# A change to a kernel

A Trainium2 kernel in raw Bass. Each change is traced through the code before it is run; then its result is given, and at the end why.

## The inputs

The reference program's inputs, by name, type and shape:

~~~text
x: float32 [32, 256, 128]
adj: float32 [32, 256, 256]
L0_gnn_epsilon: float32 []
L0_gnn_W1: float32 [128, 512]
L0_gnn_b1: float32 [512]
L0_gnn_rms_weight: float32 [512]
L0_gnn_W2: float32 [512, 128]
L0_gnn_b2: float32 [128]
L0_ffn_W_gat: float32 [128, 16]
L0_ffn_att_src: float32 [4, 4]
L0_ffn_att_dst: float32 [4, 4]
L0_ffn_b_gat: float32 [16]
L0_ffn_ln_gamma: float32 [16]
L0_ffn_ln_beta: float32 [16]
L0_ffn_W1: float32 [4, 128, 256]
L0_ffn_b1: float32 [4, 256]
L0_ffn_W2: float32 [4, 256, 128]
L0_ffn_b2: float32 [4, 128]
L0_ffn_edge_index: int32 [2, 524288]
~~~

## The kernel

This version passes the check below. Parts that the changes do not touch are left out, as marked.

~~~python
from contextlib import ExitStack
import concourse.bass as bass
from concourse import mybir
P = 128
GRAPHS, NODES, D = 32, 256, 128
H = 512
M = GRAPHS * NODES
TILES = M // P
EXPERTS, HEADS, F = 4, 4, 256
HK = HEADS * EXPERTS
EDGES = 524288
ECOLS = EDGES // P
ETILES = ECOLS + TILES
QUARTER = ECOLS // 4
ROW = 2 * HEADS + HK
OWN = M // P
SEG, KEEP1, REAL1, GROUP2, KEEP2, SENT = 128, 56, 24, 4, 56, 320
CELL = 16
BKEYS = P * CELL
SEG_B, KEEP_B1, GROUP_B2, KEEP_B2, OWNED = 128, 40, 4, 104, 384
CHUNKS = OWNED // P
BATCH = 16
K_REAL, K_FAR = 2048, 1 << 23
SEND = 10
PART = 80
FARCOLS = (ECOLS // SEG) * KEEP1
FB = 14
GATHER = 16
ACC = HEADS + HK
LN_EPS, RMS_EPS = 1e-5, 1e-6
LOW = -1e30
HC = H // P
FC = EXPERTS * F // P
GROUP, PAIR = 2 * P, 2
ARENA = 8 * OWNED * 2 + OWNED * ROW + 12 * OWNED
GROUPS = M // GROUP
KEPT = GROUPS // 4
EO = EXPERTS * D
BLOCK, SLOTS = 3, 4
BLOCKS = (GROUPS - KEPT) // BLOCK
VECTOR_BLOCKS = BLOCKS - 1
def build(nc, x, adj, eps, W1, b1, rms_w, W2, b2, W_gat, att_src, att_dst, b_gat, ln_g, ln_b,
          We1, be1, We2, be2, edges, out):
    fp32, i32, bf16 = mybir.dt.float32, mybir.dt.int32, mybir.dt.bfloat16
    ALU, ACT, AX = mybir.AluOpType, mybir.ActivationFunctionType, mybir.AxisListType
    ctx = ExitStack()
    with ctx:
        def sb(name, shape, dt=fp32):
            return ctx.enter_context(nc.sbuf_tensor("sb_" + name, shape, dt))
        def pb(name, shape, dt=fp32):
            return ctx.enter_context(nc.psum_tensor("ps_" + name, shape, dt))
        def sem(name):
            return ctx.enter_context(nc.semaphore(name))
        table = nc.dram_tensor("table", [M + 1, ROW], fp32, kind="Internal").ap()
        state = nc.dram_tensor("state", [M + 1, ROW], fp32, kind="Internal").ap()
        ident = sb("ident", [P, P])
        ones = sb("ones", [P, P])
        lower = sb("lower", [P, P])
        epsI = sb("epsI", [P, 4 * P])
        eps_c = sb("eps_c", [P, 1])
        w1 = sb("w1", [P, H])
        b1_c = sb("b1_c", [P, HC])
        rms_c = sb("rms_c", [P, HC])
        w2 = sb("w2", [P, HC, D])
        b2_r = sb("b2_r", [1, D])
        wcat = sb("wcat", [P, ROW])
        watt = sb("watt", [P, 2, HK])
        att_r = sb("att_r", [P, 2, HK])
        bgat_r = sb("bgat_r", [P, HK])
        lng_r = sb("lng_r", [P, HK])
        lnb_r = sb("lnb_r", [P, HK])
        we1 = sb("we1", [P, EXPERTS, F])
        be1_c = sb("be1_c", [P, FC])
        we2 = sb("we2", [P, FC, D])
        be2_r = sb("be2_r", [P, EO])
        xs = sb("xs", [P, TILES, D])
        x2nT = sb("x2nT", [P, M])
        outputs = nc.dram_tensor("outputs", [(GROUPS - KEPT) * P, PAIR * EO], fp32, kind="Internal").ap()
        bkeys = nc.dram_tensor("bkeys", [P * BKEYS, 1], i32, kind="Internal").ap()
        arena = sb("arena", [P, ARENA])
        def region(at):
            def take(shape, dt=fp32):
                n = 1
                for k in shape:
                    n *= k
                words = n if dt in (fp32, i32) else (n + 1) // 2
                t = arena[:, take.at:take.at + words]
                take.at += words
                assert take.at <= ARENA, take.at
                t = t if dt == fp32 else t.bitcast(dt)
                letters = "abcd"[:len(shape)]
                if len(shape) > 1:
                    t = t.rearrange(f"p ({' '.join(letters)}) -> p {' '.join(letters)}",
                                    **{c: k for c, k in zip(letters[1:], shape[1:])})
                return t
            take.at = at
            return take
        src = x2nT[:, 0:ECOLS].bitcast(i32)
        dst = x2nT[:, ECOLS:2 * ECOLS].bitcast(i32)
        take = region(0)
        sent = take([SENT])
        where = take([SENT], i32)
        adjs = take([2, 2, NODES])
        shared = take.at
        work = take([3, QUARTER])
        valid = take([4, QUARTER])
        real1 = take([ECOLS // SEG, REAL1])
        lev2 = take([ECOLS // SEG // GROUP2, KEEP2])
        rank_w = take([5, SENT])
        keys_at = 8 * OWNED * 2 + OWNED + OWNED * ROW - ECOLS
        assert take.at <= keys_at
        keys = region(keys_at)([ECOLS // SEG, SEG])
        take = region(shared)
        xn = take([2, 2, D])
        adjT = take([2, 2, NODES])
        aggT = take([2, NODES])
        sq = take([2, HC, NODES])
        rb = take([NODES])
        uu = take([2, HC, NODES])
        assert take.at <= keys_at
        take = region(keys_at + ECOLS)
        ss = take([2, HC, NODES])
        x2n = take([2, 2, D])
        x2nTc = take([2, NODES])
        tb = take([2, 2, ROW])
        take = region(0)
        terms = take([8, OWNED])
        ow = take([2, HEADS, OWNED])
        assert 2 * CHUNKS * 16 * OWN <= take.at
        own = take([OWNED])
        rows = take([OWNED, ROW])
        assert take.at == keys_at + ECOLS
        idxT = take([OWNED], i32)
        dloT = take([OWNED], bf16)
        take.at += OWNED // 2
        parts_at = take.at
        bi = take([OWNED], i32)
        bw = take([8, OWNED])
        def parts_in(at):
            return region(at)([CHUNKS, BATCH, 3, ROW], bf16)
        part_words = CHUNKS * BATCH * 3 * ROW // 2
        parts = [parts_in(parts_at), parts_in(parts_at + part_words), parts_in(8 * OWNED)]
        hot_over_terms = region(0)([CHUNKS, OWN, BATCH], bf16)
        take = region(0)
        bk = take([BKEYS])
        blev1 = take([BKEYS // SEG_B, KEEP_B1])
        blev2 = take([BKEYS // SEG_B // GROUP_B2 * KEEP_B2 + OWN])
        take = region(0)
        srcs = take([ETILES], i32)
        dsts = take([ETILES], i32)
        take = region(0)
        hh = [take([FC, GROUP]) for _ in range(2)]
        eo = take([2, PAIR, EO])
        assert take.at <= 2 * 8 * OWNED
        eo_back = region(ARENA - SLOTS * BLOCK * PAIR * EO)([SLOTS, BLOCK * PAIR, EO])
        eo_kept = x2nT[:, :].rearrange("p (t c) -> p t c", c=EO)
        iota_lo = sb("iota_lo", [P, P, FB], bf16)
        far_lo = sb("far_lo", [P, FARCOLS], bf16)
        far_hi = sb("far_hi", [P, FARCOLS], bf16)
        iota_own = sb("iota_own", [P, OWN])
        bzeros = sb("bzeros", [P, 256], i32)
        self_keys = sb("self_keys", [P, OWN], i32)
        place0 = sb("place0", [P, 1])
        far = sb("far", [P, TILES])
        valid_n = sb("valid_n", [P, 4])
        count = sb("count", [P, 4])
        last_node = sb("last_node", [P, ROW])
        stage_k = sb("stage_k", [P, 2, SEND], i32)
        stage_w = sb("stage_w", [P, 2, SEND], i32)
        stage_i = sb("stage_i", [P, 2, GATHER], i32)
        stage_r = sb("stage_r", [P, 2, GATHER, ROW])
        redo = sb("redo", [P, 1], i32)
        mark = sb("mark", [P, 1])
        st = sb("st", [P, 2, 6])
        mv = sb("mv", [P, 2, 2, 2])
        var = sb("var", [P, 6])
        root = sb("root", [P, 6])
        nhalf = sb("nhalf", [P, 6])
        newt = sb("newt", [P, 6])
        st2 = sb("st2", [P, 2, 6])
        mv2 = sb("mv2", [P, 2, 2, 2])
        idx = sb("idx", [P, 2], i32)
        zrow = sb("zrow", [P, ROW])
        st0 = sb("st0", [P, ROW])
        dstf = sb("dstf", [P, 1])
        srow = sb("srow", [P, ROW])
        drow = sb("drow", [P, ROW])
        strow = sb("strow", [P, ROW])
        newrow = sb("newrow", [P, ROW])
        small = sb("small", [P, 8, HEADS])
        vals = sb("vals", [P, ACC])
        lead = sb("lead", [P, 4])
        sidx = sb("sidx", [P, 1], i32)
        late = sb("late", [P, 2 * TILES * (ROW + HK)])
        agg = late[:, 0:TILES * ROW].rearrange("p (t c) -> p t c", c=ROW)
        odd = late[0:OWN, TILES * ROW:2 * TILES * ROW].rearrange("p (t c) -> p t c", c=ROW)
        gf = late[:, 2 * TILES * ROW:TILES * (2 * ROW + HK)].rearrange("p (t c) -> p t c", c=HK)
        gw = late[:, TILES * (2 * ROW + HK):].rearrange("p (t c) -> p t c", c=HK)
        lev1 = late[:, 0:FARCOLS].rearrange("p (g n) -> p g n", n=KEEP1)
        counted = late[:, 2 * FARCOLS:2 * FARCOLS + QUARTER]
        far_i = late[:, FARCOLS:2 * FARCOLS].bitcast(i32)
        half_block = P * FB // 2
        hot_lo = [late[:, k * half_block:(k + 1) * half_block].bitcast(bf16).rearrange("p (n c) -> p n c", c=FB) for k in range(2)]
        hot_hi = [late[:, (4 + k) * half_block // 2:(5 + k) * half_block // 2].bitcast(bf16).rearrange("p (n c) -> p n c", c=FB)
                  for k in range(2)]
        hot = [late[:, 2 * TILES * ROW:2 * TILES * ROW + CHUNKS * OWN * BATCH // 2].bitcast(bf16)
               .rearrange("p (c n b) -> p c n b", c=CHUNKS, b=BATCH), hot_over_terms]
        iota_batch = w1[:, 0:OWN * BATCH // 2].bitcast(bf16).rearrange("p (n b) -> p n b", b=BATCH)
        scratch = gf.rearrange("p t c -> p (t c)")
        eq, pen = scratch[:, 0:P], scratch[:, P:2 * P]
        masked = scratch[:, 2 * P:(2 + HEADS) * P].rearrange("p (h n) -> p h n", h=HEADS)
        a_dst = sb("a_dst", [P, TILES, HEADS])
        far_e = sb("far_e", [P, TILES, HEADS])
        gs = sb("gs", [P, 5, TILES])
        sc = sb("sc", [P, TILES, EXPERTS])
        gates = sb("gates", [P, TILES, EXPERTS])
        ps_four = pb("four", [P, 4, 512])
        bank_T = ps_four[:, 0, :]
        bank_A = ps_four[:, 1, :]
        bank_O = ps_four[:, 2, :]
        bank_S = ps_four[:, 3, :]
        ps_H = pb("H", [P, 2, HC, NODES])
        ps_T = bank_T[:, :].rearrange("p (m n) -> p m n", m=2)
        ps_A, ps_Q = bank_A[:, 0:NODES], bank_A[:, NODES:NODES + 2]
        ps_O = bank_O[:, 0:2 * D].rearrange("p (u d) -> p u d", u=2)
        ps_B = bank_O[:, 2 * D:2 * D + 2 * ROW]
        ps_F = bank_O[:, 0:TILES]
        ps_R, ps_X = bank_S[:, 0:NODES], bank_S[:, NODES:2 * NODES]
        halfH = [ps_H[:, k, 2 * j:2 * j + 2, :].rearrange("p a b -> p (a b)") for k in range(2) for j in range(2)]
        sums = [ps_H[:, :, :, :].rearrange("p a b n -> p (a b n)").rearrange("p (g w) -> p g w", g=4), ps_four[:, :, :]]
        banks = [bank_T[:, :], bank_A[:, :]] + halfH + [bank_O[:, :], bank_S[:, :]]
        names = ["valid_ready", "valid_counted", "prep", "sorted_", "sent_ready", "bzero", "iotas", "hot_built",
                 "hot_used", "far_added", "merge_in", "merge_exp", "bk_loaded", "own_prep", "own_ready",
                 "idx_in_psum", "idx_done", "far_taken", "last_loaded", "terms_in_psum", "terms_ready",
                 "exp_in", "exp_done", "back_ready", "back_in_psum", "weights_back", "maxima_back", "vals_made",
                 "hots_built", "hi_ready", "rem_ready", "mid_ready", "lo_ready", "agg_in_psum", "agg_out",
                 "odd_moved", "diff_ready", "total_in_psum", "redo_ready", "staged_k", "staged_i", "rows_moved",
                 "bk_clear", "xn_ready", "adjT_in_psum", "adjT_ready", "aggT_in_psum", "aggT_ready", "h_in_psum",
                 "sq_ready", "ss_in_psum", "u_ready", "s_ready", "o_in_psum", "x1_ready", "x2n_ready",
                 "x2nT_in_psum", "x2nT_ready", "tb_in_psum", "tb_ready", "weights", "const_a", "wcat_ready",
                 "state_init", "pool_const", "edges_loaded", "edges_ready", "sorted_over", "idx_ready", "dstf_ready",
                 "eq_ready", "as_in_psum", "mnew_ready", "ee_ready", "vals_ready", "sum_in_psum", "newrow_ready",
                 "setup_chain", "edge_chain", "gate_chain", "comb_chain", "ln1_stats", "ln1_mv", "ln2_stats",
                 "ln2_mv", "ms_ready", "newton", "root_ready", "rb_in_psum", "rb_ready", "gate_newton", "agg_in",
                 "gates_e", "gates_exp", "gates_ready", "hh_in_psum", "hh_ready", "eo_in_psum", "eo_used",
                 "combined", "others_combined", "sum_chain", "gated", "iota_done", "zero_done"]
        s = {n: sem(n) for n in names}
        x_loaded = [sem(f"x_loaded{p}") for p in range(2)]
        adj_loaded = [sem(f"adj_loaded{p}") for p in range(2)]
        scattered = [sem(f"scattered{p}") for p in range(2)]
        gathered = [sem(f"gathered{p}") for p in range(2)]
        tb_stored = [sem(f"tb_stored{p}") for p in range(2)]
        src_in, dst_in, state_in, row_stored = ([sem(f"{n}{p}") for p in range(2)]
                                                for n in ("src_in", "dst_in", "state_in", "row_stored"))
        out_stored = [sem(f"out_stored{p}") for p in range(2)]
        eo_stored = [sem(f"eo_stored{p}") for p in range(2)]
        quarter_loaded = [sem(f"quarter_loaded{k}") for k in range(4)]
        eo_loaded = [sem(f"eo_loaded{k}") for k in range(SLOTS)]
        x_t = x.rearrange("g (u q) d -> g q u d", q=P)
        adj_t = adj.rearrange("g (u q) m -> g q u m", q=P)
        out_t = out.rearrange("g (u q) d -> g q u d", q=P)
        out_g = outputs.rearrange("(g p) c -> g p c", p=P)
        out_b = outputs.rearrange("(b g p) c -> b p g c", g=BLOCK, p=P)
        tab_t = table[0:M, :].rearrange("(g u q) c -> g q u c", u=2, q=P)
        FIRST, LOOP_FROM, LOOP_TO, END = -2, 6, GRAPHS - 2, GRAPHS + 5
        def piped(eng, step):
            for i in range(FIRST, LOOP_FROM):
                step(i, i % 2)
            with eng.Fori(LOOP_FROM // 2, LOOP_TO // 2) as j:
                step(2 * j, 0)
                step(2 * j + 1, 1)
            for i in range(LOOP_TO, END):
                step(i, i % 2)
        def on(i, lag):
            return not isinstance(i, int) or 0 <= i - lag < GRAPHS
        def some(eng, semaphore, value, most=GRAPHS):
            if not isinstance(value, int):
                eng.wait_ge(semaphore, value)
            elif value > 0:
                eng.wait_ge(semaphore, value if most is None else min(value, most))
        def alone(eng):
            eng.wait_ge(s["pool_const"], 2)
        def half(i, p):
            return (i - p) // 2 if isinstance(i, int) else (i - p) >> 1
        def batch_rows(k):
            return rows.rearrange("p (c n) v -> p c n v", c=CHUNKS)[:, :, k * BATCH:(k + 1) * BATCH, :]
        others = [(eo_kept[:, t, :], TILES - PAIR * KEPT + t, None) for t in range(PAIR * KEPT)]
        for b in range(VECTOR_BLOCKS, BLOCKS):
# ... lines 289 to 291 left out
        def _(sp):
# ... lines 293 to 313 left out
            ):
                with nc.allow_non_contiguous_dma(reason="small constants"):
                    sp.dma_start(to, of).then_inc(s["weights"], 16)
                n += 1
            assert n == 16
            sp.wait_ge(s["bk_clear"], 1)
            for k in range(8):
                sp.dma_start(bkeys.rearrange("(p c) one -> p (c one)", p=P)[:, k * 256:(k + 1) * 256], bzeros[:, :]).then_inc(s["bzero"], 16)
            def step(i, p):
                q = 1 - p
                if on(i, -2):
                    some(sp, x_loaded[p], 16 * half(i + 2, p), None)
                    sp.dma_start(xs[:, bass.ds(2 * (i + 2), 2), :], x_t[bass.ds(i + 2, 1), :, :, :][0]).then_inc(x_loaded[p], 16)
                if on(i, -1):
                    some(sp, s["adjT_in_psum"], i)
                    sp.dma_start(adjs[:, q, :, :], adj_t[bass.ds(i + 1, 1), :, :, :][0]).then_inc(adj_loaded[q], 16)
                if on(i, 5):
                    sp.wait_ge(s["tb_ready"], i - 4)
                    sp.dma_start(tab_t[bass.ds(i - 5, 1), :, :, :][0], tb[:, q, :, :]).then_inc(tb_stored[q], 16)
# ... lines 333 to 341 left out
            def ostore(g, p):
                sp.wait_ge(s["eo_used"], PAIR * g + PAIR)
                sp.dma_start(out_g[bass.ds(g, 1), :, :][0], eo[:, p, :, :].rearrange("p k c -> p (k c)")).then_inc(eo_stored[p], 16)
# ... lines 345 to 347 left out
            sp.wait_ge(s["agg_out"], 8)
            sp.dma_start(agg[OWN:P, :, :], odd[:, :, :]).then_inc(s["odd_moved"], 16)
            sp.wait_ge(s["redo_ready"], 1)
            again = sp.value_load(redo[0:1, 0:1], min_val=0, max_val=1)
            with sp.If(again > 0):
                sp.wait_ge(s["sorted_over"], 1)
                sp.dma_start(srcs[:, 0:ECOLS], edges[0, :].rearrange("(p c) -> p c", p=P)).then_inc(s["edges_loaded"], 16)
                sp.dma_start(dsts[:, 0:ECOLS], edges[1, :].rearrange("(p c) -> p c", p=P)).then_inc(s["edges_loaded"], 16)
# ... lines 356 to 361 left out
                sp.dma_start(agg[:, :, :], state[0:M, :].rearrange("(t q) c -> q t c", q=P)).then_inc(s["agg_in"], 16)
            def rstore(g, n, signal):
                sp.dma_start(out_t[bass.ds(g, n), :, :, :].rearrange("g q u d -> q g u d"),
                             xs[:, bass.ds(PAIR * g, PAIR * n), :].rearrange("q (g u) d -> q g u d", g=n)).then_inc(signal, 16)
            for b in range(VECTOR_BLOCKS):
                sp.wait_ge(s["combined"], b + 1)
# ... lines 368 to 383 left out
        def _(pool):
# ... lines 385 to 395 left out
            pool.iota(iota_lo[:, :, :], pattern=[[1, P], [0, FB]], base=0, channel_multiplier=0, allow_small_or_imprecise_dtypes=True).then_inc(s["iotas"], 1)
            pool.iota(iota_own[:, :], pattern=[[1, OWN]], base=0, channel_multiplier=0, allow_small_or_imprecise_dtypes=True).then_inc(s["iotas"], 1)
            pool.iota(place0[:, :], pattern=[[0, 1]], base=0, channel_multiplier=CELL, allow_small_or_imprecise_dtypes=True).then_inc(s["iotas"], 1)
            pool.iota(self_keys[:, :], pattern=[[1 << 13, OWN]], base=(K_REAL << 13) + M - 1, channel_multiplier=OWN << 13).then_inc(s["iotas"], 1)
            last_place = pool.to_reg(P * BKEYS - 1)
            pool.wait_ge(s["bzero"], 8 * 16)
            def send(j, p, n):
                pool.wait_ge(s["sent_ready"], (n >> 2) + 1)
                if not isinstance(n, int):
                    pool.wait_ge(scattered[p], 16 * SEND * n)
                pool.tensor_copy(stage_k[:, p, :], sent.bitcast(i32)[:, bass.ds(j * SEND, SEND)]).then_inc(s["staged_k"], 1)
                pool.tensor_copy(stage_w[:, p, :], where[:, bass.ds(j * SEND, SEND)]).then_inc(s["staged_k"], 1)
                both = pool.to_reg(2 * j + 2)
                alone(pool)
                pool.wait_ge(s["staged_k"], both)
                for c in range(SEND):
                    pool.indirect_dma_start(bkeys, bass.IndirectOffsetOnAxis(ap=stage_w[:, p, c:c + 1], axis=0), stage_k[:, p, c:c + 1], None,
                                            bounds_check=last_place, oob_is_err=False).then_inc(scattered[p], 16)
# ... lines 414 to 421 left out
            def fetch(j, p, n):
                pool.wait_ge(s["idx_done"], (n >> 2) + 1)
                pool.tensor_copy(stage_i[:, p, :], idxT[:, bass.ds(j * GATHER, GATHER)]).then_inc(s["staged_i"], 1)
                one = pool.to_reg(j + 1)
                alone(pool)
                pool.wait_ge(s["staged_i"], one)
                for c in range(GATHER):
                    pool.indirect_dma_start(stage_r[:, p, c, :], None, table[0:M, :], bass.IndirectOffsetOnAxis(ap=stage_i[:, p, c:c + 1], axis=0),
                                            bounds_check=last_source, oob_is_err=False).then_inc(gathered[p], 16)
            def move(j, p, n):
                pool.wait_ge(gathered[p], 16 * GATHER * (n + 1))
                pool.tensor_copy(rows[:, bass.ds(j * GATHER, GATHER), :], stage_r[:, p, :, :]).then_inc(s["rows_moved"], 1)
                pool.wait_ge(s["rows_moved"], j + 1)
            fetch(0, 0, 0)
            fetch(1, 1, 0)
            BEFORE_KEYS = (OWNED * ROW - ECOLS) // (ROW * GATHER) // 2
            assert (2 * BEFORE_KEYS - 2) * GATHER * ROW <= OWNED * ROW - ECOLS
            for first, past in ((1, BEFORE_KEYS), (BEFORE_KEYS, OWNED // GATHER // 2)):
                if first > 1:
# ... lines 441 to 450 left out
            with pool.If(again > 0):
                pool.wait_ge(s["sorted_over"], 1)
                pool.iota(srcs[:, ECOLS:ETILES], pattern=[[P, TILES]], base=0, channel_multiplier=1).then_inc(s["iota_done"], 1)
                pool.iota(dsts[:, ECOLS:ETILES], pattern=[[P, TILES]], base=0, channel_multiplier=1).then_inc(s["iota_done"], 1)
                pool.wait_ge(s["state_init"], 16 * (TILES + 2))
                last_row = pool.to_reg(M)
                def gather(rows, source, column, signal):
                    pool.indirect_dma_start(rows[:, :], None, source, bass.IndirectOffsetOnAxis(ap=idx[:, column:column + 1], axis=0),
                                            bounds_check=last_row, oob_is_err=False).then_inc(signal, 16)
                def edge_tile(t, p):
                    done, indices = pool.to_reg(t + 1), pool.to_reg(2 * t + 2)
                    alone(pool)
                    pool.wait_ge(s["idx_ready"], indices)
                    gather(srow, table, 0, src_in[p])
                    gather(drow, table, 1, dst_in[p])
                    gather(strow, state, 1, state_in[p])
                    alone(pool)
                    pool.wait_ge(s["newrow_ready"], done)
                    pool.indirect_dma_start(state, bass.IndirectOffsetOnAxis(ap=sidx[:, 0:1], axis=0), newrow[:, :], None,
                                            bounds_check=last_row, oob_is_err=False).then_inc(row_stored[p], 16)
# ... lines 471 to 483 left out
        def _(pe):
# ... lines 485 to 553 left out
            piped(pe, step)
            for c in range(CHUNKS):
                pe.wait_ge(s["own_ready"], c + 1)
                for k in range(2):
                    last = nc.tensor.transpose(halfH[c][:, k * P:(k + 1) * P], bw[:, k, c * P:(c + 1) * P], ident[:, :])
                last.then_inc(s["idx_in_psum"], 1)
            obank = [bank_T[:, :], bank_A[:, :]]
            pe.wait_ge(s["idx_done"], CHUNKS)
            def experts(g, p, outs):
                def counts(b):
                    pe.wait_ge(s["hot_built"], 4 * g + b + 1)
                    for c in range(FB):
                        last = nc.tensor.matmul(ps_F, hot_lo[b % 2][:, :, c], hot_hi[b % 2][:, :, c],
                                                start=(isinstance(g, int) and g + b + c == 0),
                                                stop=(isinstance(g, int) and g == GROUPS - 1 and b == 3 and c == FB - 1))
                    last.then_inc(s["hot_used"], 1)
# ... lines 570 to 603 left out
            pe.wait_ge(s["rows_moved"], OWNED // GATHER)
            pe.wait_ge(s["idx_done"], CHUNKS)
            for n in range(2 * HEADS):
                for c in range(CHUNKS):
                    last = nc.tensor.transpose(banks[n % 8][:, c * P:(c + 1) * P], rows[:, c * P:(c + 1) * P, n], ident[:, :])
                last.then_inc(s["terms_in_psum"], 1)
            for k in range(2 * HEADS):
# ... lines 611 to 613 left out
                wt = terms[:, (k + HEADS) % (2 * HEADS), :]
                for c in range(CHUNKS):
                    last = nc.tensor.transpose(banks[k][:, c * P:(c + 1) * P], wt[:, c * P:(c + 1) * P], ident[:, :])
                last.then_inc(s["back_in_psum"], 1)
            for k in range(P // BATCH):
# ... lines 619 to 622 left out
                for b in range(BATCH):
                    at = b % 4 * 3 * ROW
                    for c in range(CHUNKS):
                        last = nc.tensor.matmul(sums[k % 2][0:OWN, b // 4, at:at + 3 * ROW], hot[k % 2][:, c, :, b],
                                                parts[k % 3][:, c, b, :, :].rearrange("p s v -> p (s v)"),
                                                start=(c == 0), stop=(c == CHUNKS - 1))
                last.then_inc(s["agg_in_psum"], 1)
            again = pe.value_load(redo[0:1, 0:1], min_val=0, max_val=1)
            with pe.If(again > 0):
                def edge_tile(t, p, j):
                    pe.wait_ge(s["dstf_ready"], t + 1)
                    pe.wait_ge(src_in[p], 16 * j + 16)
                    nc.tensor.matmul(bank_T[:, 0:P], dstf[:, 0:1].to_broadcast([P, P]), ident[:, :], start=True, stop=True)
                    for h in range(HEADS):
                        last = nc.tensor.matmul(halfH[0][:, h * P:(h + 1) * P], srow[:, h:h + 1].to_broadcast([P, P]),
                                                ident[:, :], start=True, stop=True)
                    last.then_inc(s["as_in_psum"], 1)
                    pe.wait_ge(s["vals_ready"], t + 1)
                    nc.tensor.matmul(bank_S[:, 0:ACC], eq[:, :], vals[:, :], start=True, stop=True).then_inc(s["sum_in_psum"], 1)
# ... lines 642 to 683 left out
            def experts(g, p):
                some(act, s["eo_in_psum"], 2 * g - 2, None)
                for e in range(EXPERTS):
                    act.wait_ge(s["hh_in_psum"], 4 * g + e + 1)
                    for c in range(2):
                        last = nc.scalar.activation(hh[p][:, 2 * e + c, :], halfH[e][:, c * GROUP:(c + 1) * GROUP], ACT.Gelu,
                                                    bias=be1_c[:, 2 * e + c:2 * e + c + 1])
                    last.then_inc(s["hh_ready"], 1)
# ... lines 692 to 708 left out
            def hi(k):
                if k >= 3:
                    act.wait_ge(s["agg_in_psum"], k - 2)
                nc.scalar.activation(parts[k % 3][:, :, :, 0, :], batch_rows(k), ACT.Identity).then_inc(s["hi_ready"], 1)
# ... lines 713 to 742 left out
        def _(dve):
            V = nc.vector
            prep_n = [0]
            def plink(ins):
                prep_n[0] += 1
                ins.then_inc(s["prep"], 1)
                dve.wait_ge(s["prep"], prep_n[0])
# ... lines 750 to 765 left out
            def top(sources, outs, passes):
                for n in range(passes):
                    marks = []
                    for x_, o in zip(sources, outs):
                        V.max(o[:, 8 * n:8 * n + 8], x_).then_inc(s["sorted_"], 1)
                        sorts[0] += 1
                        marks.append(sorts[0])
                    for x_, o, mark in zip(sources, outs, marks):
                        dve.wait_ge(s["sorted_"], mark)
                        V.match_replace(x_, o[:, 8 * n:8 * n + 8], x_, 0.0).then_inc(s["sorted_"], 1)
                        sorts[0] += 1
                    dve.wait_ge(s["sorted_"], sorts[0])
            def take_keys(first, past):
                for g in range(0, ECOLS // SEG, 4):
                    top([keys[:, g + u, :] for u in range(4)], [lev1[:, g + u, first:past] for u in range(4)], (past - first) // 8)
            take_keys(0, REAL1)
            first_real = 2.0 ** -125
            assert K_REAL << 13 == 1 << 24
            plink(V.scalar_tensor_tensor(real1, lev1[:, :, 0:REAL1], first_real, lev1[:, :, 0:REAL1], ALU.is_ge, ALU.mult))
            for g in range(0, 8, 4):
# ... lines 786 to 790 left out
            for k in range(SENT // PART):
                first, past = k * PART, (k + 1) * PART
                at, new = slice(first, past), slice(max(first, 1), past)
                top([lev2.rearrange("p a b -> p (a b)")], [sent[:, at]], PART // 8)
                plink(V.tensor_scalar(where[:, at], sent[:, at].bitcast(i32), 19, None, ALU.logical_shift_right))
                plink(V.tensor_scalar(owner[:, at], where[:, at], -float(K_REAL // OWN), None, ALU.add))
                V.tensor_scalar(bad[:, at], owner[:, at], 0.0, float(1 << 22), ALU.is_lt, ALU.mult)
                plink(V.tensor_tensor(same[:, new], owner[:, new], owner[:, new.start - 1:past - 1], ALU.is_equal))
# ... lines 799 to 805 left out
            def link1(ins):
                setup[0] += 1
                ins.then_inc(s["setup_chain"], 1)
                dve.wait_ge(s["setup_chain"], setup[0])
# ... lines 810 to 819 left out
            def link(name, value, ins):
                ins.then_inc(s[name], 1)
                dve.wait_ge(s[name], value)
            def mean_var(k, n, src, stats, mvs):
                for u in range(2):
                    last = V.bn_stats(stats[:, u, :], src[u])
                last.then_inc(s[f"{k}_stats"], 1)
                alone(dve)
                dve.wait_ge(s[f"{k}_stats"], n)
                for u in range(2):
                    last = V.bn_aggr(mvs[:, u, :], stats[:, u, :])
                last.then_inc(s[f"{k}_mv"], 1)
            def rsqrt(name, v, y, w, scratch, count, fillers=()):
                n, fillers = [0], list(fillers)
                def chain(ins):
                    n[0] += 1
                    ins.then_inc(s[name], 1)
                    if fillers:
                        fillers.pop(0)()
                    dve.wait_ge(s[name], count * NEWTON_LINKS + n[0])
# ... lines 840 to 842 left out
                for it in range(3):
# ... lines 844 to 846 left out
                    if it < 2:
                        chain(last)
                assert n[0] == NEWTON_LINKS and not fillers
                return last
            NEWTON_LINKS = 10
            def tiles(g):
                return [xs[:, bass.ds(2 * g + u, 1), :].squeeze(1) for u in range(2)]
# ... lines 854 to 874 left out
                    def table_out():
                        dve.wait_ge(s["tb_in_psum"], i - 4)
                        some(dve, tb_stored[q], 16 * half(i - 5, q), None)
                        V.tensor_copy(tb[:, q, :, :], ps_B.rearrange("p (u c) -> p u c", u=2)).then_inc(s["tb_ready"], 1)
                    fillers.append(table_out)
                if on(i, -2):
                    def load_stats():
                        alone(dve)
                        dve.wait_ge(x_loaded[p], 16 * half(i + 2, p) + 16)
                        V.bn_stats(st[:, 0, :], tiles(i + 2)[0])
                    def aggregate():
                        alone(dve)
                        dve.wait_ge(s["ln1_stats"], i + 3)
                        V.bn_aggr(mv[:, p, 0, :], st[:, 0, :])
# ... lines 889 to 930 left out
            def slink(ins):
                own_n[0] += 1
                ins.then_inc(s["own_prep"], 1)
                dve.wait_ge(s["own_prep"], own_n[0])
# ... lines 935 to 939 left out
            top([blev1[:, GROUP_B2 * u:GROUP_B2 * (u + 1), :].rearrange("p a b -> p (a b)") for u in range(4)],
                [blev2[:, u * KEEP_B2:(u + 1) * KEEP_B2] for u in range(4)], KEEP_B2 // 8)
            slink(V.tensor_copy(blev2[:, 4 * KEEP_B2:4 * KEEP_B2 + OWN], self_keys[:, :].bitcast(fp32)))
            index, dlo, self_, nself, empty, lastw, nlast, tmp = (bw[:, k, :] for k in range(8))
            for c in range(CHUNKS):
                at = slice(c * P, (c + 1) * P)
                top([blev2], [own[:, at]], P // 8)
# ... lines 947 to 950 left out
                slink(V.tensor_scalar(self_[:, at], index[:, at].bitcast(i32), float(M - 1), None, ALU.is_equal))
                V.tensor_scalar(bi[:, at], bi[:, at], OWN - 1, None, ALU.bitwise_and)
                slink(V.tensor_tensor(tmp[:, at], tmp[:, at], self_[:, at], ALU.mult))
                V.tensor_copy(dlo[:, at], bi[:, at])
# ... lines 955 to 968 left out
            plink(V.tensor_copy(far_lo[:, :], far_i))
            plink(V.tensor_scalar(far_i, k1, 7, None, ALU.logical_shift_right))
            plink(V.tensor_scalar(far_hi[:, :], far_i, -float(K_FAR >> 7), None, ALU.add))
            obank = [bank_T[:, :], bank_A[:, :]]
            def hot_block(b, k):
                if not isinstance(b, int) or b < FARCOLS // FB:
                    some(dve, s["hot_used"], b - 1, None)
                    V.tensor_tensor(hot_lo[k], far_lo[:, bass.ds(b * FB, FB)].unsqueeze(1).to_broadcast([P, P, FB]),
                                    iota_lo[:, :, :], ALU.is_equal)
                    V.tensor_tensor(hot_hi[k], far_hi[:, bass.ds(b * FB, FB)].unsqueeze(1).to_broadcast([P, OWN, FB]),
                                    iota_lo[:, 0:OWN, :], ALU.is_equal).then_inc(s["hot_built"], 1)
            def hots(g):
                for k in range(PAIR):
                    hot_block(4 * g + 2 * k + 2, 0)
                    if not isinstance(g, int) or g > 0:
                        eout(g - 1, k)
                    hot_block(4 * g + 2 * k + 3, 1)
            def eout(g, k):
                dve.wait_ge(s["eo_in_psum"], PAIR * g + k + 1)
                V.tensor_tensor(eout.to(g, k), obank[k], be2_r[:, :], ALU.add).then_inc(s["eo_used"], 1)
            def in_buffer(p):
                return lambda g, k: eo[:, p, k, :]
            def kept(g, k):
                return eo_kept[:, bass.ds(PAIR * (g - GROUPS + KEPT) + k, 1), :].squeeze(1)
            hot_block(0, 0)
            hot_block(1, 1)
            hots(0)
            eout.to = in_buffer(0)
            hots(1)
            eout.to = in_buffer(1)
            hots(2)
            with dve.Fori(1, (GROUPS - KEPT) // 2) as j:
                for p in range(2):
                    dve.wait_ge(eo_stored[p], 16 * j)
                    eout.to = in_buffer(p)
                    hots(2 * j + p + 1)
            eout.to = kept
            with dve.Fori((GROUPS - KEPT) // 2, GROUPS // 2 - 1) as j:
                hots(2 * j + 1)
                hots(2 * j + 2)
            hots(GROUPS - 1)
            eout(GROUPS - 1, 0)
            eout(GROUPS - 1, 1)
            dve.wait_ge(s["hot_used"], 4 * GROUPS)
            V.tensor_copy(far[:, :], ps_F).then_inc(s["far_added"], 1)
            dve.wait_ge(s["far_added"], 1)
            dve.wait_ge(s["valid_counted"], 4)
            V.reduce_sum(count[:, 1:2], valid_n[:, :], AX.X)
            slink(V.reduce_sum(count[:, 2:3], far[:, :], AX.X))
            slink(V.tensor_tensor(count[:, 3:4], count[:, 0:1], count[:, 1:2], ALU.add))
            slink(V.tensor_tensor(count[:, 3:4], count[:, 3:4], count[:, 2:3], ALU.subtract))
            V.tensor_scalar(count[:, 3:4], count[:, 3:4], float(OWN - OWNED), None, ALU.add).then_inc(s["diff_ready"], 1)
            dve.wait_ge(s["total_in_psum"], 1)
            V.tensor_scalar(redo[:, :], bank_S[:, 0:1], 0.5, None, ALU.is_gt).then_inc(s["redo_ready"], 1)
            far_s, far_h = last_node[:, 0:HEADS], last_node[:, 2 * HEADS:ROW]
            NH = [P, TILES, HEADS]
            dve.wait_ge(s["last_loaded"], 32)
            slink(V.tensor_tensor(far_e[:, :, :], a_dst[:, :, :], far_s.unsqueeze(1).to_broadcast(NH), ALU.add))
            slink(V.scalar_tensor_tensor(far_e[:, :, :], far_e[:, :, :], 0.2, far_e[:, :, :], ALU.mult, ALU.max))
            slink(V.tensor_scalar(gs[:, 0, :], far[:, :], 0.5, None, ALU.is_lt))
            slink(V.tensor_scalar(gs[:, 0, :], gs[:, 0, :], LOW, None, ALU.mult))
            slink(V.tensor_tensor(far_e[:, :, :], far_e[:, :, :], gs[:, 0, :].unsqueeze(2).to_broadcast(NH), ALU.add))
            slink(V.tensor_scalar(empty, empty, LOW, None, ALU.mult))
            slink(V.tensor_scalar(tmp, self_, LOW, None, ALU.mult))
            for p in range(2):
                dve.wait_ge(eo_stored[p], 16 * (GROUPS - KEPT) // 2)
            def hots_of(k):
                for c in range(CHUNKS):
                    last = V.tensor_tensor(hot[k % 2][:, c, :, :],
                                           dloT[:, c * P + BATCH * k:c * P + BATCH * (k + 1)].unsqueeze(1).to_broadcast([P, OWN, BATCH]),
                                           iota_batch, ALU.is_equal)
                last.then_inc(s["hots_built"], 1)
            slink(V.tensor_copy(iota_batch, iota_own[:, :].unsqueeze(2).to_broadcast([P, OWN, BATCH])))
            hots_of(0)
            SH = [P, HEADS, OWNED]
            def each(m):
                return m.unsqueeze(1).to_broadcast(SH)
            a_s, a_d = terms[:, 0:HEADS, :], terms[:, HEADS:2 * HEADS, :]
            w0, w1_ = (ow[:, k, :, :] for k in range(2))
            dve.wait_ge(s["terms_ready"], 8)
            slink(V.tensor_tensor(a_d, a_d, each(self_), ALU.mult))
            for h in range(HEADS):
                V.tensor_tensor_scan(w0[:, h, :], nself, a_d[:, h, :], 0.0, ALU.mult, ALU.add)
            slink(V.tensor_tensor(a_s, a_s, each(empty), ALU.add))
            for h in range(HEADS):
                last = V.tensor_tensor_scan(a_d[:, h, :], tmp, a_s[:, h, :], LOW, ALU.add, ALU.max)
            slink(last)
            slink(V.tensor_tensor(a_d, a_d, each(lastw), ALU.mult))
            for h in range(HEADS):
                last = V.tensor_tensor_scan(w1_[:, h, ::-1], nlast[:, ::-1], a_d[:, h, ::-1], 0.0, ALU.mult, ALU.add)
            slink(V.tensor_tensor(a_s, a_s, w0, ALU.add))
            slink(V.tensor_tensor(w1_, w1_, w0, ALU.add))
            slink(V.scalar_tensor_tensor(a_s, a_s, 0.2, a_s, ALU.mult, ALU.max))
            slink(V.scalar_tensor_tensor(w1_, w1_, 0.2, w1_, ALU.mult, ALU.max))
            V.tensor_tensor(a_s, a_s, w1_, ALU.subtract).then_inc(s["exp_in"], 1)
            V.tensor_tensor(a_d, w1_, each(self_), ALU.mult).then_inc(s["back_ready"], 1)
            for h in range(HEADS):
                at = slice(2 * HEADS + h * EXPERTS, 2 * HEADS + (h + 1) * EXPERTS)
                dve.wait_ge(s["weights_back"], h + 1)
                last = V.tensor_tensor(rows[:, :, at], rows[:, :, at],
                                       rows[:, :, HEADS + h].unsqueeze(2).to_broadcast([P, OWNED, EXPERTS]), ALU.mult)
            last.then_inc(s["vals_made"], 1)
            def remainder(k):
                dve.wait_ge(s["hi_ready"], k + 1)
                V.tensor_tensor(batch_rows(k), batch_rows(k), parts[k % 3][:, :, :, 0, :], ALU.subtract).then_inc(s["rem_ready"], 1)
            def lowest(k):
                dve.wait_ge(s["mid_ready"], k + 1)
                V.tensor_tensor(parts[k % 3][:, :, :, 2, :], batch_rows(k), parts[k % 3][:, :, :, 1, :], ALU.subtract).then_inc(s["lo_ready"], 1)
            def take_bank(k):
                dve.wait_ge(s["agg_in_psum"], k + 1)
                by_part = sums[k % 2][0:OWN, :, 0:4 * 3 * ROW].rearrange("p g (t u s v) -> p g t u s v", u=2, s=3, v=ROW)
                tiles_ = slice(BATCH // 2 * k, BATCH // 2 * (k + 1))
                outs = [m[0:OWN, tiles_, :].rearrange("p (g t) v -> p g t v", g=4) for m in (agg, odd)]
                for u, o in enumerate(outs):
                    last = V.reduce_sum(o, by_part[:, :, :, u, :, :].rearrange("p g t s v -> p g t v s"), AX.X)
                last.then_inc(s["agg_out"], 1)
            dve.wait_ge(s["maxima_back"], HEADS)
            hots_of(1)
            remainder(0)
            for k in range(P // BATCH):
                if k + 1 < P // BATCH:
                    remainder(k + 1)
                lowest(k)
                if k >= 1:
                    take_bank(k - 1)
                    if k + 1 < P // BATCH:
                        hots_of(k + 1)
            take_bank(P // BATCH - 1)
            dve.wait_ge(s["odd_moved"], 16)
            dve.wait_ge(s["agg_out"], 8)
            old_m, den_n, acc_n = agg[:, :, 0:HEADS], agg[:, :, HEADS:2 * HEADS], agg[:, :, 2 * HEADS:ROW]
            slink(V.tensor_tensor(a_dst[:, :, :], old_m, far_e[:, :, :], ALU.max))
            V.tensor_tensor(old_m, old_m, a_dst[:, :, :], ALU.subtract)
            V.tensor_tensor(far_e[:, :, :], far_e[:, :, :], a_dst[:, :, :], ALU.subtract).then_inc(s["merge_in"], 1)
            dve.wait_ge(s["merge_exp"], 1)
            V.tensor_tensor(den_n, den_n, old_m, ALU.mult)
            slink(V.tensor_tensor(far_e[:, :, :], far_e[:, :, :], far[:, :].unsqueeze(2).to_broadcast(NH), ALU.mult))
            for h in range(HEADS):
                at = slice(h * EXPERTS, (h + 1) * EXPERTS)
                V.tensor_tensor(acc_n[:, :, at], acc_n[:, :, at], old_m[:, :, h].unsqueeze(2).to_broadcast([P, TILES, EXPERTS]), ALU.mult)
                last = V.tensor_tensor(gf[:, :, at], far_e[:, :, h].unsqueeze(2).to_broadcast([P, TILES, EXPERTS]),
                                       far_h[:, at].unsqueeze(1).to_broadcast([P, TILES, EXPERTS]), ALU.mult)
            slink(last)
            slink(V.tensor_tensor(den_n, den_n, far_e[:, :, :], ALU.add))
            slink(V.tensor_tensor(acc_n, acc_n, gf[:, :, :], ALU.add))
            dve.wait_ge(s["redo_ready"], 1)
            again = dve.value_load(redo[0:1, 0:1], min_val=0, max_val=1)
            with dve.If(again > 0):
                V.memset(mark[:, :], 0.0).then_inc(s["sorted_over"], 1)
                dve.wait_ge(s["edges_loaded"], 32)
                V.tensor_scalar(srcs[:, 0:ECOLS], srcs[:, 0:ECOLS], M - 1, None, ALU.min).then_inc(s["edges_ready"], 1)
                V.tensor_scalar(dsts[:, 0:ECOLS], dsts[:, 0:ECOLS], M, None, ALU.min).then_inc(s["edges_ready"], 1)
                dve.wait_ge(s["edges_ready"], 2)
                dve.wait_ge(s["iota_done"], 2)
                LINKS = 11
                def edge_tile(t, p, j):
                    k = [0]
                    def chain(ins):
                        k[0] += 1
                        ins.then_inc(s["edge_chain"], 1)
                        dve.wait_ge(s["edge_chain"], LINKS * t + k[0])
                    some(dve, row_stored[1 - p], 16 * j + 16 * p, None)
                    V.tensor_copy(idx[:, 0:1], srcs[:, bass.ds(t, 1)]).then_inc(s["idx_ready"], 1)
                    V.tensor_copy(idx[:, 1:2], dsts[:, bass.ds(t, 1)]).then_inc(s["idx_ready"], 1)
                    V.tensor_copy(dstf[:, :], dsts[:, bass.ds(t, 1)]).then_inc(s["dstf_ready"], 1)
                    dve.wait_ge(s["dstf_ready"], t + 1)
                    dve.wait_ge(s["as_in_psum"], t + 1)
                    V.tensor_scalar(eq[:, :], bank_T[:, 0:P], dstf[:, 0:1], None, ALU.is_equal).then_inc(s["eq_ready"], 1)
                    dve.wait_ge(s["eq_ready"], t + 1)
                    chain(V.tensor_scalar(pen[:, :], eq[:, :], -1.0, -LOW, ALU.add, ALU.mult))
                    chain(V.tensor_tensor(masked[:, :, :], halfH[0].rearrange("p (h n) -> p h n", h=HEADS),
                                          pen[:, :].unsqueeze(1).to_broadcast([P, HEADS, P]), ALU.add))
                    chain(V.reduce_max(small[:, 0, :], masked[:, :, :], AX.X))
                    for signal in (src_in, dst_in, state_in):
                        dve.wait_ge(signal[p], 16 * j + 16)
                    V.tensor_tensor(small[:, 1, :], srow[:, 0:HEADS], drow[:, HEADS:2 * HEADS], ALU.add)
                    chain(V.tensor_tensor(small[:, 0, :], small[:, 0, :], drow[:, HEADS:2 * HEADS], ALU.add))
                    chain(V.scalar_tensor_tensor(small[:, 6:8, :], small[:, 0:2, :], 0.2, small[:, 0:2, :], ALU.mult, ALU.max))
                    chain(V.tensor_tensor(newrow[:, 0:HEADS], small[:, 6, :], strow[:, 0:HEADS], ALU.max))
                    V.tensor_tensor(small[:, 2, :], small[:, 7, :], newrow[:, 0:HEADS], ALU.subtract)
                    V.tensor_tensor(small[:, 3, :], strow[:, 0:HEADS], newrow[:, 0:HEADS], ALU.subtract).then_inc(s["mnew_ready"], 1)
                    chain(V.tensor_tensor(masked[:, 0, :], eq[:, :], lower[:, :], ALU.mult))
                    chain(V.reduce_sum(lead[:, 0:1], masked[:, 0, :], AX.X))
                    chain(V.tensor_scalar(lead[:, 1:2], lead[:, 0:1], 1.0, float(1 << 20), ALU.min, ALU.mult))
                    V.tensor_tensor(sidx[:, :], lead[:, 1:2], dstf[:, :], ALU.add)
                    dve.wait_ge(s["ee_ready"], t + 1)
                    V.tensor_copy(vals[:, 0:HEADS], small[:, 4, :])
                    V.tensor_tensor(vals[:, HEADS:ACC].rearrange("p (h k) -> p h k", h=HEADS),
                                    srow[:, 2 * HEADS:ROW].rearrange("p (h k) -> p h k", h=HEADS),
                                    small[:, 4, :].unsqueeze(2).to_broadcast([P, HEADS, EXPERTS]), ALU.mult).then_inc(s["vals_ready"], 1)
                    V.tensor_tensor(newrow[:, HEADS:2 * HEADS], strow[:, HEADS:2 * HEADS], small[:, 5, :], ALU.mult)
                    chain(V.tensor_tensor(newrow[:, 2 * HEADS:ROW].rearrange("p (h k) -> p h k", h=HEADS),
                                          strow[:, 2 * HEADS:ROW].rearrange("p (h k) -> p h k", h=HEADS),
                                          small[:, 5, :].unsqueeze(2).to_broadcast([P, HEADS, EXPERTS]), ALU.mult))
                    dve.wait_ge(s["sum_in_psum"], t + 1)
                    chain(V.tensor_tensor(newrow[:, HEADS:ROW], newrow[:, HEADS:ROW], bank_S[:, 0:ACC], ALU.add))
                    V.tensor_copy(lead[:, 2:3], lead[:, 0:1]).then_inc(s["newrow_ready"], 1)
                    assert k[0] == LINKS, k[0]
                edge_tile(0, 0, 0)
                edge_tile(1, 1, 0)
                with dve.Fori(1, ETILES // 2) as j:
                    edge_tile(2 * j, 0, j)
                    edge_tile(2 * j + 1, 1, j)
                dve.wait_ge(s["agg_in"], 16)
            gates_n = [0]
            def glink(ins):
                gates_n[0] += 1
                ins.then_inc(s["gate_chain"], 1)
                dve.wait_ge(s["gate_chain"], gates_n[0])
            def heads(t):
                return t.rearrange("p t (h k) -> p t h k", h=HEADS)
            def over(t, shape, axis):
                return t.unsqueeze(axis).to_broadcast(shape)
            T16 = [P, TILES, HK]
            den = agg[:, :, HEADS:2 * HEADS]
            glink(V.tensor_scalar(den, den, 1e-16, None, ALU.add))
            glink(V.reciprocal(den, den))
            for t in range(HEADS):
                last = V.tensor_tensor(gf[:, :, t * EXPERTS:(t + 1) * EXPERTS], agg[:, :, 2 * HEADS + t * EXPERTS:2 * HEADS + (t + 1) * EXPERTS],
                                       over(agg[:, :, HEADS + t], [P, TILES, EXPERTS], 2), ALU.mult)
            glink(last)
            glink(V.tensor_tensor(gf[:, :, :], gf[:, :, :], over(bgat_r[:, :], T16, 1), ALU.add))
            mean, gvar, groot = gs[:, 0, :], gs[:, 1, :], gs[:, 2, :]
            glink(V.reduce_sum(mean, gf[:, :, :], AX.X))
            glink(V.tensor_scalar(mean, mean, 1.0 / HK, None, ALU.mult))
            glink(V.tensor_tensor(gf[:, :, :], gf[:, :, :], over(mean, T16, 2), ALU.subtract))
            glink(V.tensor_tensor(gw[:, :, :], gf[:, :, :], gf[:, :, :], ALU.mult))
            glink(V.reduce_sum(gvar, gw[:, :, :], AX.X))
            glink(V.tensor_scalar(gvar, gvar, 1.0 / HK, LN_EPS, ALU.mult, ALU.add))
            glink(rsqrt("gate_newton", gvar, groot, gs[:, 3, :], gs[:, 4, :], 0))
            glink(V.tensor_tensor(gf[:, :, :], gf[:, :, :], over(groot, T16, 2), ALU.mult))
            glink(V.tensor_tensor(gf[:, :, :], gf[:, :, :], over(lng_r[:, :], T16, 1), ALU.mult))
            glink(V.tensor_tensor(gf[:, :, :], gf[:, :, :], over(lnb_r[:, :], T16, 1), ALU.add))
            glink(V.reduce_sum(sc[:, :, :], gf[:, :, :].rearrange("p t (h k) -> p t k h", h=HEADS), AX.X))
            glink(V.tensor_scalar(sc[:, :, :], sc[:, :, :], 1.0 / HEADS, None, ALU.mult))
            beaten = gw[:, :, 0:12].rearrange("p t (e f) -> p t e f", e=EXPERTS)
            for f in range(EXPERTS):
                for e in range(f + 1, EXPERTS):
                    V.tensor_tensor(beaten[:, :, e, f], sc[:, :, f], sc[:, :, e], ALU.is_ge)
# ... lines 1208 to 1233 left out
_INS = ["x", "adj", "L0_gnn_epsilon", "L0_gnn_W1", "L0_gnn_b1", "L0_gnn_rms_weight", "L0_gnn_W2", "L0_gnn_b2",
        "L0_ffn_W_gat", "L0_ffn_att_src", "L0_ffn_att_dst", "L0_ffn_b_gat", "L0_ffn_ln_gamma", "L0_ffn_ln_beta",
        "L0_ffn_W1", "L0_ffn_b1", "L0_ffn_W2", "L0_ffn_b2", "L0_ffn_edge_index"]
def kernel(**inputs):
# ... lines 1238 to 1243 left out
    for name in _INS:
# ... lines 1245 to 1248 left out
        args.append(nc.dram_tensor(f"in_{name}", a.shape, mb.dt.from_np(a.dtype), kind="ExternalInput").ap())
    args.append(nc.dram_tensor("out_x", (GRAPHS, NODES, D), mb.dt.float32, kind="ExternalOutput").ap())
# ... lines 1251 to 1254 left out
~~~

## The check

Each version is built for the chip and then run in the instruction-level simulator with its race detector on. The run must end, and the outputs must be finite and agree with the reference within bounds. A version can fail by a data race, a semaphore race, a deadlock, NaN or inf, wrong values, a read of memory that it has not written, or a refusal by the build. The simulator fills memory that was never written with NaN and refuses most reads of bytes that still belong to an earlier tile.

## Change 1, to the kernel above

~~~diff
--- before.py
+++ after.py
@@ -126,7 +126,6 @@
         take = region(0)
         terms = take([8, OWNED])
         ow = take([2, HEADS, OWNED])
-        assert 2 * CHUNKS * 16 * OWN <= take.at
         own = take([OWNED])
         rows = take([OWNED, ROW])
         assert take.at == keys_at + ECOLS
@@ -170,7 +169,7 @@
         stage_i = sb("stage_i", [P, 2, GATHER], i32)
         stage_r = sb("stage_r", [P, 2, GATHER, ROW])
         redo = sb("redo", [P, 1], i32)
-        mark = sb("mark", [P, 1])
+        signal = sb("signal", [P, 1])
         st = sb("st", [P, 2, 6])
         mv = sb("mv", [P, 2, 2, 2])
         var = sb("var", [P, 6])
@@ -1056,9 +1055,9 @@
             slink(V.tensor_tensor(a_d, a_d, each(lastw), ALU.mult))
             for h in range(HEADS):
                 last = V.tensor_tensor_scan(w1_[:, h, ::-1], nlast[:, ::-1], a_d[:, h, ::-1], 0.0, ALU.mult, ALU.add)
-            slink(V.tensor_tensor(a_s, a_s, w0, ALU.add))
+            V.tensor_tensor(a_s, a_s, w0, ALU.add)
             slink(V.tensor_tensor(w1_, w1_, w0, ALU.add))
-            slink(V.scalar_tensor_tensor(a_s, a_s, 0.2, a_s, ALU.mult, ALU.max))
+            V.scalar_tensor_tensor(a_s, a_s, 0.2, a_s, ALU.mult, ALU.max)
             slink(V.scalar_tensor_tensor(w1_, w1_, 0.2, w1_, ALU.mult, ALU.max))
             V.tensor_tensor(a_s, a_s, w1_, ALU.subtract).then_inc(s["exp_in"], 1)
             V.tensor_tensor(a_d, w1_, each(self_), ALU.mult).then_inc(s["back_ready"], 1)
@@ -1114,7 +1113,7 @@
             dve.wait_ge(s["redo_ready"], 1)
             again = dve.value_load(redo[0:1, 0:1], min_val=0, max_val=1)
             with dve.If(again > 0):
-                V.memset(mark[:, :], 0.0).then_inc(s["sorted_over"], 1)
+                V.memset(signal[:, :], 0.0).then_inc(s["sorted_over"], 1)
                 dve.wait_ge(s["edges_loaded"], 32)
                 V.tensor_scalar(srcs[:, 0:ECOLS], srcs[:, 0:ECOLS], M - 1, None, ALU.min).then_inc(s["edges_ready"], 1)
                 V.tensor_scalar(dsts[:, 0:ECOLS], dsts[:, 0:ECOLS], M, None, ALU.min).then_inc(s["edges_ready"], 1)
~~~

### Trace

1. The hunks, in order.
 - The `assert 2 * CHUNKS * 16 * OWN <= take.at` goes. It concerns the arena layout around `terms` and `ow`.
 - `mark = sb("mark", [P, 1])` becomes `signal = sb("signal", [P, 1])`, the same shape and dtype.
 - Two `slink(...)` wrappers go on VectorE, around `a_s = a_s + w0` and around the `scalar_tensor_tensor` on `a_s`. Semaphore `own_prep` and the buffers `terms` and `ow` are involved.
 - The `memset` in the redo branch now names `signal`.

2. The assert. M = 32*256 = 8192, so OWN = 64 and CHUNKS = 384/128 = 3. The left side is 2*3*16*64 = 6144. `terms` takes 8*384 = 3072 words and `ow` takes 2*4*384 = 3072, so `take.at` is 6144. The condition held with equality. An assert allocates nothing, so no address moves.

3. The rename. Is another `signal` in the way? `gather(..., signal)` and `rstore(g, n, signal)` take it as a parameter. The `for signal in (src_in, dst_in, state_in)` stands inside `edge_tile`, which makes the name local to that function only. The `V.memset(signal[:, :], 0.0)` is in the enclosing vector function, whose printed lines do not assign the name, so it resolves to the tensor in `build`. The loop name `mark` in `top` was local already. The memset only writes the tensor, and its `sorted_over` increment stays. No SBUF growth: one [P, 1] tensor replaces another.

4. The count on `own_prep`. `slink` does `own_n[0] += 1`, increments, then waits for `own_n[0]`. Two fewer calls lower both increments and later waited values by two, since the number is formed as the code is built. No printed wait uses a literal `own_prep` value. This neither hangs nor lets a wait pass early.

5. The changed sequence, on VectorE:
 - S: four scans, h = 0..3, `V.tensor_tensor_scan(w1_[:, h, ::-1], nlast[:, ::-1], a_d[:, h, ::-1], ...)`, none wrapped in `slink`.
 - A: `V.tensor_tensor(a_s, a_s, w0, ALU.add)`, now bare.
 - B: `slink(V.tensor_tensor(w1_, w1_, w0, ALU.add))`.
 - C: the `scalar_tensor_tensor` on `a_s`, now bare.
 - D: `slink(...)` of the same on `w1_`.
 - E: `a_s - w1_`, with `exp_in`; then `a_d` from `w1_`, with `back_ready`.

6. Does C read `a_s` before A is done? Between them stands B's increment and its wait. The Trainium skill's PSUM page calls the VectorE queue strict FIFO, and the engine-attached increment fires on completion; B comes behind A, so a wait on B stands behind A as well. C is covered. Likewise E reads the `a_s` of C after the wait on D, and the `w1_` of D after that same wait.

7. Do the inputs of A hold? `w0` was written by the first scan loop, followed by `slink(V.tensor_tensor(a_s, a_s, each(empty), ALU.add))`, whose wait covers it and that `a_s`. The `a_d` and `nlast` that S reads are behind `slink(... each(lastw) ...)`. Covered.

8. Does B read `w1_` after S has finished? B's inputs are `w1_` [P, 4, 384] and `w0`. The writers of `w1_` are the four scans of S. Before the change, the wait inside the `slink` on A stood behind S and ahead of B, so it served S too: the scan loop assigns `last` but never links it, unlike the previous loop, which has `slink(last)`. With A bare, the last wait ahead of B is the one for `each(lastw)`, which precedes S. B's own wait comes after B has been issued. So B reads and rewrites in place bytes that S writes, with nothing between but the unsynchronised A.

9. Does issue order close this? The Trainium skill's VectorE page says the DRAIN does not make a same-engine read-after-write safe, and that such a pair needs a semaphore. It also reports that one intervening DVE op removed the stale read on silicon in its measured cases. Here A does intervene for the scan of h = 3, so the values might well come out right. That is a measured timing, though, not an ordering wait, and a race detector looks for the ordering. The read-after-write and write-after-write on `w1_` stay unordered.

10. Downstream, `exp_in` and `back_ready` are still incremented once each by E's two instructions. Nothing hangs there.

11. The rename, the assert and the `a_s` links close. What remains is the pair S and B on `w1_`, which lies on every run and is the first thing met; wrong values would need the stale read actually to occur. The forecast is a data race reported on `w1_` (the `ow` region).

Verdict before the run: it fails with a data race (chance of passing: 6 in 100).

### Result

The version failed with a data race.

~~~text
RaceCondition: Single-core race (core 0)
READ(sb_arena) without proper synchronization with prior op WRITE(sb_arena) which is DVE instruction #2623, but this READ is only synchronized with DVE instructions through #2622.
Prior Instruction I-6720 : DVE TensorScalarPtr wait:S[own_prep]>=29 out=[dt.float32@sb_arena_set+4991:[[19968, 128], [-1, 384]]] in=[dt.float32@sb_arena_set+19583:[[19968, 128], [-1, 384]], 0, dt.float32@sb_arena_set+1919:[[19968, 128], [-1, 384]]] op0=AluOpType.mult reverse0=False op1=AluOpType.add reverse1=False apply_transpose=False is_tensor_scalar_addr=False is_scalar_tensor_tensor=True is_tensor_tensor_scan=True negate_second_output=False 
Current Instruction I-6725 : DVE TensorTensor out=[dt.float32@sb_arena_set+4608:[[19968, 128], [1, 1536]]] in=[dt.float32@sb_arena_set+4608:[[19968, 128], [1, 1536]], dt.float32@sb_arena_set+3072:[[19968, 128], [1, 1536]]] op=AluOpType.add  update:S[own_prep]++1
~~~

## Trying a fix

Step 8 found it. I-6720 is the h = 0 scan writing `w1_` backwards from 4991 (4608 + 383); I-6725 is B, reading 1536 words from 4608. B lacks a wait behind #2623. The scans need their own link, which leaves A bare.

~~~diff
--- before.py
+++ after.py
@@ -1056,4 +1056,5 @@
             for h in range(HEADS):
                 last = V.tensor_tensor_scan(w1_[:, h, ::-1], nlast[:, ::-1], a_d[:, h, ::-1], 0.0, ALU.mult, ALU.add)
+            slink(last)
             V.tensor_tensor(a_s, a_s, w0, ALU.add)
             slink(V.tensor_tensor(w1_, w1_, w0, ALU.add))
~~~

The increment on the h = 3 scan stands behind all four scans, so its wait orders B after every write of `w1_`. A and C stay bare, covered by the waits on B and D. The `own_prep` values are counted while the code is built, so the extra link shifts increments and waits together. The remaining risk is a literal `own_prep` value or another hidden fault in the left-out lines, which seems unlikely. Chance of passing: 95 in 100.

The patched version passed the check.

The run confirms that the link on the last scan orders the `w1_` add, and that A and C may stay bare in the simulator (the patched version was not run on a chip). The patch cures the fault. It gives up issuing A before the scans finish, although A does not touch `w1_`, and it saves one wait where the change saved two. A `slink` on A would serve too.

## Why change 1 failed

The deciding rule behind the message: a VectorE read of bytes that VectorE wrote needs a wait that covers the write, or an explicit drain. Before the change, the wait in `slink(V.tensor_tensor(a_s, a_s, w0, ALU.add))` protected these lines, because it stood behind the scans.

For a chip, the Trainium skill's VectorE page says the DRAIN does not make a same-engine read-after-write safe, but that one intervening DVE op removed the stale read in its measured cases. Three scans and the `a_s` add follow the h = 0 scan, and only that add follows h = 3. Harm is therefore unclear (not run).

The trace in hindsight. The forecast of a data race was right. Step 8 decided it and holds. Step 3 rested partly on left-out lines of the vector function, and step 4's count likewise on printed waits only. Step 6 inferred, from FIFO order and increments on completion, that a bare `a_s` op is covered by the next link's wait. The patched version keeps both `a_s` ops bare and passes, which settles this for both, in the simulator only.

To carry over. When a completion wait is removed from one VectorE instruction, check every earlier unlinked writer that the same wait was covering, not only the operands of the instruction that lost it.
